# A change to a kernel

A Trainium2 kernel in Tile for eight cores. Each change is traced through the code before it is run; then its result is given, and at the end why.

## The kernel

This version passes the check below. Parts that the changes do not touch are left out, as marked.

~~~python
import ml_dtypes
import numpy as np
import concourse.bass as bass
import concourse.tile as tile
from concourse import mybir
F32 = mybir.dt.float32
BF16 = mybir.dt.bfloat16
ALU = mybir.AluOpType
ACT = mybir.ActivationFunctionType
L = 6
H = 16
T = 256
HB = 34
W = T + HB
NK = T + 33
EPS_LN = 1e-5
INNER = 341
RG = [list(range(8))]
def input_shard_spec():
    return {}
def _tables():
    f = np.arange(32)
# ... lines 23 to 25 left out
    def tab(t, sign):
        t = np.asarray(t, np.float64)
        ang = t[None, :] * inv[:, None]
        s = sc[:, None] ** (sign * (t - 111.0)[None, :] / 16.0)
        r = np.stack([np.cos(ang) * s, -np.sin(ang) * s, np.sin(ang) * s], 1)
        return np.tile(r, (4, 1, 1))
# ... lines 32 to 34 left out
def _masks():
    m = np.zeros((2, 32, 128), np.float32)
    i = np.arange(32)[:, None]
    a = np.arange(64)[None, :]
    m[:, :, 0:64] = np.where((a >= i) & (a <= i + 32), 0.0, -1e30)
    m[0, 0, 64:96] = -1e30
    return np.tile(m, (1, 4, 1))
# ... lines 42 to 45 left out
    def tab(t, sign):
        t = np.asarray(t, np.float64)[:, None]
        s = sc[None, :] ** (sign * (t - 48.0) / 16.0)
        return np.stack([np.cos(t * inv) * s, np.sin(t * inv) * s], 1)
# ... lines 50 to 73 left out
    for cc in range(8):
# ... lines 75 to 88 left out
def kernel(tc, ins, outs):
# ... lines 90 to 93 left out
    with es:
        cp = es.enter_context(tc.tile_pool(name="cp", bufs=1))
        e2 = contextlib.ExitStack()
        wk = e2.enter_context(tc.tile_pool(name="wk", bufs=2))
        wk3 = e2.enter_context(tc.tile_pool(name="wk3", bufs=3))
        ps = e2.enter_context(tc.tile_pool(name="ps", bufs=1, space=bass.MemoryType.PSUM))
        def bankA():
            return ps.tile([128, 512], F32, name="bankA", bufs=2)
        def bankM():
            return ps.tile([128, 512], F32, name="bankM", bufs=2)
        bS = ps.tile([128, 2, 512], F32, name="bS")
        bO = ps.tile([128, 2, 512], F32, name="bO")
        V = nc.vector
        class _Act:
            def __init__(self):
                self.pre = None
                self.seen = []
            def _dep(self, inst, to):
                tc.add_manual_dep(inst.ins, to.ins.name, mybir.DependencyInfo(mybir.DependencyClass.NoSync, mybir.DependencyReason.DATA), reason="function set order")
            def load(self, name):
                p = nc.scalar.preload_act_table_set(name)
                for i in self.seen:
                    self._dep(p, i)
                self.pre, self.seen = p, []
            def _run(self, i, func=None):
                if func in (ACT.Square, ACT.Identity, ACT.Copy):
                    return i
                if self.pre is not None:
                    self._dep(i, self.pre)
                self.seen.append(i)
                return i
            def activation(self, **kw):
                return self._run(nc.scalar.activation(**kw), kw["func"])
            def copy(self, **kw):
                return self._run(nc.scalar.copy(**kw), ACT.Copy)
        S = _Act()
        G = nc.gpsimd
        MM = nc.tensor.matmul
        pid = nc.partition_id()
        half = pid % 2
        slot = (pid // 2) * 2
        x4 = cp.tile([128, 4, 128], BF16, name="x4")
# ... lines 136 to 140 left out
        cbf = cp.tile([128, cn.shape[1]], BF16, name="cbf")
        nc.scalar.dma_start(out=cbf[:], in_=cdram[:, :])
        def C(n):
            o, w = co[n]
            return cbf[:, o:o + w]
        ident = C("ident")
        b32 = C("b32")
        den = C("den")
        ti, te = C("ti"), C("te")
        hmask = C("hmask").rearrange("p (g m) -> p g m", g=8)
        def load(name, shape, ap, eng=None):
            t = cp.tile(shape, BF16, name=name)
            (eng or nc.sync).dma_start(out=t[:], in_=ap)
            return t
        cvec = load("cvec", [128, 1], ins["L0_c"][bass.ds(pid // 2, 1), :].rearrange("o p -> p o"), nc.gpsimd)
        wmod = load("wmod", [128, 768], ins["L0_wmod"][:, :], nc.scalar)
        wa = cp.tile([128, 4, 128], BF16, name="wa")
# ... lines 158 to 160 left out
        rows4 = cp.tile([4, 128], BF16, name="rows4")
        for j, n in enumerate(("bq", "bk", "bv", "bo")):
            nc.sync.dma_start(out=rows4[j:j + 1, :], in_=ins["L0_attn_" + n].rearrange("(o p) -> o p", o=1))
        bvrow = load("bvrow", [1, 128], ins["L0_attn_bv"].rearrange("(o p) -> o p", o=1))
        md = nc.inline_tensor(_masks().astype(ml_dtypes.bfloat16))
        mask = cp.tile([128, 128], BF16, name="mask")
        nc.gpsimd.dma_start(out=mask[:], in_=md[bass.ds(half, 1), :, :].rearrange("o p q -> p (o q)"))
        fl = np.zeros((2, 128, 1), np.float32)
        fl[1] = 1.0
        fd = nc.inline_tensor(fl)
        flag = cp.tile([128, 1], F32, name="flag")
        nc.gpsimd.dma_start(out=flag[:], in_=fd[bass.ds(half, 1), :, :].rearrange("o p q -> p (o q)"))
        r6 = cp.tile([6, 128 * 3 + 682], BF16, name="r6")
        o = 0
        ro = {}
        for n, w in (("ln_g", 128), ("ln_b", 128), ("b2", 128), ("b1", 682)):
            nc.sync.dma_start(out=r6[:, o:o + w], in_=ins["L0_ffn_" + n][:, :])
            ro[n] = o
            o += w
        qs6 = cp.tile([6, 2, 64], BF16, name="qs6")
        for qk, n in enumerate(("q_scale", "k_scale")):
            nc.sync.dma_start(out=qs6[:, qk, :], in_=ins["L0_ffn_" + n][:, :])
        td = nc.inline_tensor(_tables())
        tabf = cp.tile([128, 6 * 256 + 3 * 37], F32, name="tabf")
        wqkv = cp.tile([128, L, 3072], BF16, name="wqkv")
        wo = cp.tile([128, L, 8, 128], BF16, name="wo")
        w1 = cp.tile([128, L, 682], BF16, name="w1")
        w2 = cp.tile([128, L, 3, 128], BF16, name="w2")
        for l in range(L):
            nc.sync.dma_start(out=wqkv[:, l, :], in_=ins["L0_ffn_Wqkv"][l])
            if l == 0:
                nc.sync.dma_start(out=tabf[:], in_=td[:, :])
            nc.sync.dma_start(out=w1[:, l, :], in_=ins["L0_ffn_W1"][l])
            nc.sync.dma_start(out=wo[:, l], in_=ins["L0_ffn_Wo"][l].rearrange("(c r) d -> r c d", r=128))
            nc.sync.dma_start(out=w2[:, l, 0:2, :], in_=ins["L0_ffn_W2"][l, 0:256].rearrange("(c r) d -> r c d", r=128))
            nc.sync.dma_start(out=w2[0:85, l, 2, :], in_=ins["L0_ffn_W2"][l, 256:341])
        tab = tabf[:, 0:1536].rearrange("p (a b) -> p a b", a=6)
        tabh = tabf[:, 1536:].rearrange("p (a b) -> p a b", a=3)
        Vz = [cp.tile([128, 4, 1024], BF16, name="Vz0")]
        epsc = cp.tile([128, 1], F32, name="epsc")
        V.memset(epsc[:], EPS_LN)
        tiny = cp.tile([128, 1], F32, name="tiny")
        V.memset(tiny[:], 2.0 ** -64)
        SET = "natural_log_exp_and_others"
        S.load(SET)
        def modulation(cvec, T_, mps):
            c0 = T_([128, 1], F32, "mc0")
            V.tensor_scalar(out=c0[:], in0=cvec[:], scalar1=-80.0, scalar2=None, op0=ALU.max)
            th = T_([128, 1], F32, "th")
            nc.scalar.activation(out=th[:], in_=c0[:], func=ACT.Exp, scale=-1.0)
            th1 = T_([128, 1], F32, "th1")
            V.tensor_scalar(out=th1[:], in0=th[:], scalar1=1.0, scalar2=None, op0=ALU.add)
            th2 = T_([128, 1], F32, "th2")
            V.reciprocal(out=th2[:], in_=th1[:])
            sc_ = T_([128, 1], BF16, "sc_")
            V.tensor_tensor(out=sc_[:], in0=th2[:], in1=cvec[:], op=ALU.mult)
            for j in range(6):
                MM(mps[:, j:j + 1], lhsT=wmod[:, j * 128:(j + 1) * 128], rhs=sc_[:], start=True, stop=True)
            mod = T_([128, 6], F32, "mod")
            V.tensor_copy(out=mod[:], in_=mps[:, 0:6])
            modp = T_([128, 6], F32, "modp")
            V.tensor_scalar(out=modp[:], in0=mod[:], scalar1=1.0, scalar2=None, op0=ALU.add)
            gsg = T_([128, 6], F32, "gsg")
            V.tensor_scalar(out=gsg[:], in0=mod[:], scalar1=0.0, scalar2=2.0, op0=ALU.is_ge, op1=ALU.mult)
            gab = T_([128, 6], F32, "gab")
            V.scalar_tensor_tensor(out=gab[:], in0=mod[:], scalar=-1.0, in1=mod[:], op0=ALU.mult, op1=ALU.max)
            V.tensor_scalar(out=gab[:], in0=gab[:], scalar1=0.25, scalar2=None, op0=ALU.max)
            gg = T_([128, 6], F32, "gg")
            V.scalar_tensor_tensor(out=gg[:], in0=gsg[:], scalar=-1.0, in1=gab[:], op0=ALU.add, op1=ALU.mult)
            return mod, modp, gg
        mod, modp, gg = modulation(cvec, lambda sh, dt, n: cp.tile(sh, dt, name=n), bankA())
        sa, ca, ga = mod[:, 0:1], modp[:, 1:2], gg[:, 2:3]
        sb, cb, gb = mod[:, 3:4], modp[:, 4:5], gg[:, 5:6]
        hT = cp.tile([128, 512], BF16, name="hT")
        xT = cp.tile([128, W], F32, name="xT")
        ph = bankA()
        px = bankA()
        mv = cp.tile([128, 4, V.BN_AGGR_DIM], F32, name="mv")
        lg = cp.tile([128, 4], F32, name="lg")
        rs = cp.tile([128, 4], F32, name="rs")
        for j in range(4):
            sn = wk.tile([128, V.BN_STATS_DIM], F32, name="sn")
            V.bn_stats(out=sn[:], in_=x4[:, j, :])
            V.bn_aggr(out=mv[:, j, :], in_=sn[:])
        S.activation(out=lg[:], in_=mv[:, :, 1], func=ACT.Ln, bias=epsc[:])
        S.activation(out=rs[:], in_=lg[:], func=ACT.Exp, scale=-0.5)
        for j in range(4):
            xn = wk.tile([128, 128], BF16, name="xn")
            V.tensor_scalar(out=xn[:], in0=x4[:, j, :], scalar1=mv[:, j, 0:1], scalar2=rs[:, j:j + 1], op0=ALU.subtract, op1=ALU.mult)
            MM(ph[:, j * 128:(j + 1) * 128], lhsT=xn[:], rhs=ident, start=True, stop=True)
            MM(px[:, j * 128:(j + 1) * 128], lhsT=x4[:, j, :], rhs=ident, start=True, stop=True)
        S.activation(out=hT[:], in_=ph[:], func=ACT.Identity, scale=ca, bias=sa)
        wps = bankA()
        for j in range(4):
            MM(wps[:, j * 128:(j + 1) * 128], lhsT=wa[:, j, :], rhs=ident, start=True, stop=True)
        wT = cp.tile([128, 4, 128], BF16, name="wT")
        V.tensor_copy(out=wT[:], in_=wps[:].rearrange("p (a b) -> p a b", a=4))
        aps_ = bankM()
        MM(aps_[:, 0:4], lhsT=rows4[:], rhs=ident[0:4, 0:4], start=True, stop=True)
        veca = cp.tile([128, 4], F32, name="veca")
        V.tensor_copy(out=veca[:], in_=aps_[:, 0:4])
        onesr = cp.tile([1, 128], BF16, name="onesr")
        V.memset(onesr[:], 1.0)
        MM(aps_[:, 128:256], lhsT=onesr[:], rhs=bvrow[:], start=True, stop=True)
        bvr = cp.tile([128, 128], F32, name="bvr")
        V.tensor_copy(out=bvr[:], in_=aps_[:, 128:256])
        gbo = cp.tile([128, 1], F32, name="gbo")
        V.tensor_tensor(out=gbo[:], in0=veca[:, 3:4], in1=ga, op=ALU.mult)
        V.tensor_scalar(out=xT[:], in0=px[:, 222:512], scalar1=gbo[:], scalar2=None, op0=ALU.add)
        big = wk.tile([128, 8192], BF16, name="big", bufs=1)
        wbd = big[:, 4096:5120].rearrange("p (a b) -> p a b", a=16)
        bmask = C("bmask")
        V.tensor_tensor(out=wbd, in0=wrf[:].unsqueeze(1).to_broadcast([128, 16, 64]),
                        in1=bmask.unsqueeze(2).to_broadcast([128, 16, 64]), op=ALU.mult)
        wbf = big[:, 4096:5120]
        kps = bankA()
        MM(kps[:], lhsT=wT[:, 1, :], rhs=hT[:], start=True, stop=True)
        kT = cp.tile([128, 512], BF16, name="kT")
        V.tensor_scalar(out=kT[:], in0=kps[:], scalar1=veca[:, 1:2], scalar2=None, op0=ALU.add)
        ksq = cp.tile([128, 512], BF16, name="ksq")
        S.activation(out=ksq[:], in_=kps[:], func=ACT.Square, bias=veca[:, 1:2])
        eps_ = bankM()
        for j in range(4):
            MM(eps_[:, j * 16:(j + 1) * 16], lhsT=ksq[:, j * 128:(j + 1) * 128], rhs=bmask, start=True, stop=True)
        va = cp.tile([128, 4, 144], BF16, name="va")
        S.activation(out=va[:, :, 128:144], in_=eps_[:, 0:64].rearrange("p (a b) -> p a b", a=4), func=ACT.Exp, scale=-0.5)
        vp = bankA()
        for j in range(4):
            MM(vp[:, j * 128:(j + 1) * 128], lhsT=hT[:, j * 128:(j + 1) * 128], rhs=wT[:, 2, :], start=True, stop=True)
        vt = cp.tile([128, 4, 128], BF16, name="vt")
        V.tensor_tensor(out=vt[:], in0=vp[:].rearrange("p (a b) -> p a b", a=4), in1=bvr[:].unsqueeze(1).to_broadcast([128, 4, 128]), op=ALU.add)
        V.tensor_tensor(out=va[:, :, 0:128].rearrange("p a (h d) -> p a h d", h=16), in0=vt[:].rearrange("p a (h d) -> p a h d", h=16),
                        in1=va[:, :, 128:144].unsqueeze(3).to_broadcast([128, 4, 16, 8]), op=ALU.mult)
        alpha = big[:, 0:4096].rearrange("p (a b) -> p a b", a=4)
        for j in range(4):
            for hh in range(2):
                lp = bankM()
                MM(lp[:], lhsT=kT[:, j * 128:(j + 1) * 128], rhs=wbf[:, hh * 512:(hh + 1) * 512], start=True, stop=True)
                S.activation(out=alpha[:, j, hh * 512:(hh + 1) * 512], in_=lp[:], func=ACT.Exp)
        qps = bankA()
        MM(qps[:, 0:W], lhsT=wT[:, 0, :], rhs=hT[:, 222:512], start=True, stop=True)
        qT = cp.tile([128, W], BF16, name="qT")
        V.tensor_scalar(out=qT[:], in0=qps[:, 0:W], scalar1=veca[:, 0:1], scalar2=None, op0=ALU.add)
        vps = bankA()
        col = 0
        place = {}
# ... lines 307 to 310 left out
        CH = [(0, 128), (128, 128), (256, 85)]
# ... lines 312 to 317 left out
        vec = cp.tile([128, col], F32, name="vec")
        b1c = place["b1", 0, 0]
        V.tensor_copy(out=vec[:, 0:b1c], in_=vps[:, 0:b1c])
        lnb16 = cp.tile([128, 6], BF16, name="lnb16")
        V.tensor_copy(out=lnb16[:], in_=vps[:, place["ln_b"]:place["ln_b"] + 6])
        def b1v(t):
            return t[:, b1c:b1c + 36].rearrange("p (a c l) -> p a c l", a=2, c=3)
# ... lines 325 to 327 left out
        qr6 = cp.tile([6, 2, 2, 4, 32], BF16, name="qr6")
# ... lines 329 to 334 left out
        scal = cp.tile([128, L, 2, 2], F32, name="scal")
        V.tensor_copy(out=scal[:], in_=sps[:, 0:24].rearrange("p (k x l) -> p l k x", k=2, x=2))
        def vcol(key, l):
            return vec[:, place[key] + l: place[key] + l + 1]
        D = cp.tile([128, 8], F32, name="D")
        Db = cp.tile([128, 8], BF16, name="Db")
        nbd = big[:, 6144:7168].rearrange("p (a b) -> p a b", a=8)
        dbd = big[:, 7168:8192].rearrange("p (a b) -> p a b", a=8)
        phi = wk.tile([128, 8, W], BF16, name="phi", tag="KR")
# ... lines 344 to 354 left out
        V.tensor_copy(out=Db[:], in_=D[:])
# ... lines 356 to 364 left out
        rza = cp.tile([128, 1], F32, name="rza")
        V.reciprocal(out=rza[:], in_=za[:, 0:1])
        zfs = cp.tile([128, W], F32, name="zfs")
        V.tensor_scalar(out=rza[:], in0=rza[:], scalar1=2.0 ** -24, scalar2=None, op0=ALU.mult)
        V.tensor_scalar(out=zfs[:], in0=zf[:, 0:W], scalar1=1e-6 * 2.0 ** -24, scalar2=None, op0=ALU.mult)
        V.scalar_tensor_tensor(out=zfs[:], in0=dn[:, 0:W], scalar=rza[:], in1=zfs[:], op0=ALU.mult, op1=ALU.add)
        S.activation(out=zfs[:], in_=zfs[:], func=ACT.Ln)
        rdn = cp.tile([128, W], F32, name="rdn")
        S.activation(out=rdn[:], in_=zfs[:], func=ACT.Exp, scale=-1.0)
        ctx = cp.tile([128, W], BF16, name="ctx")
        V.scalar_tensor_tensor(out=ctx[:], in0=nm[:, 0:W], scalar=rza[:], in1=rdn[:], op0=ALU.mult, op1=ALU.mult)
        op_ = bankA()
        MM(op_[:, 0:W], lhsT=wT[:, 3, :], rhs=ctx[:], start=True, stop=True)
        AXX = mybir.AxisListType.X
        def chk_a():
            w2s = cp.tile([128, 64], BF16, name="w2s")
# ... lines 381 to 383 left out
            mxs = cp.tile([128, 3], F32, name="mxs")
            V.memset(mxs[:], 0.0)
            V.tensor_reduce(out=mxs[:, 0:1], in_=va[:, :, 128:144], axis=mybir.AxisListType.XY, op=ALU.min)
            V.tensor_reduce(out=mxs[0:64, 1:2], in_=wn[0:64, 0:16], axis=AXX, op=ALU.max)
            V.tensor_reduce(out=mxs[:, 2:3], in_=zfc[:], axis=AXX, op=ALU.max, apply_absolute_value=True)
            ok = cp.tile([128, 1], F32, name="ok")
            V.tensor_scalar(out=ok[:], in0=mxs[:, 0:1], scalar1=9e-27, scalar2=None, op0=ALU.is_ge)
            V.scalar_tensor_tensor(out=ok[:], in0=mxs[:, 1:2], scalar=53.0, in1=ok[:], op0=ALU.is_le, op1=ALU.mult)
            V.scalar_tensor_tensor(out=ok[:], in0=mxs[:, 2:3], scalar=42.6, in1=ok[:], op0=ALU.is_le, op1=ALU.mult)
            V.scalar_tensor_tensor(out=ok[:], in0=zac[:], scalar=1e9, in1=ok[:], op0=ALU.is_le, op1=ALU.mult)
            V.scalar_tensor_tensor(out=ok[:], in0=zac[:], scalar=1e-9, in1=ok[:], op0=ALU.is_ge, op1=ALU.mult)
            return ok
        zfc = cp.tile([128, W], F32, name="zfc")
        S.activation(out=zfc[:], in_=zf[:, 0:W], func=ACT.Ln, scale=2.0 ** -24)
        zac = cp.tile([128, 1], F32, name="zac")
        V.tensor_copy(out=zac[:], in_=za[:, 0:1])
        x1b = cp.tile([128, W], BF16, name="x1b")
        V.scalar_tensor_tensor(out=x1b[:], in0=op_[:, 0:W], scalar=ga, in1=xT[:], op0=ALU.mult, op1=ALU.add)
        x1 = cp.tile([128, W], F32, name="x1")
        V.scalar_tensor_tensor(out=x1[:], in0=op_[:, 0:W], scalar=ga, in1=xT[:], op0=ALU.mult, op1=ALU.add)
        def lnorm(src, src_bf, n, out_fn):
            cps = bankM()
            MM(cps[:, 0:n], lhsT=C("cen"), rhs=src_bf, start=True, stop=True)
            mp = cps if n <= 256 else bankA()
            MM(mp[:, 512 - n:512], lhsT=C("mean"), rhs=src_bf, start=True, stop=True)
            sq = wk.tile([128, W], BF16, name="sqln")
            S.activation(out=sq[:, 0:n], in_=cps[:, 0:n], func=ACT.Square)
            xc = wk.tile([128, W], F32, name="xc", bufs=1)
            V.tensor_tensor(out=xc[:, 0:n], in0=src, in1=mp[:, 512 - n:512], op=ALU.subtract)
            MM(cps[:, 0:n], lhsT=C("mean"), rhs=sq[:, 0:n], start=True, stop=True)
            S.activation(out=cps[:, 0:n], in_=cps[:, 0:n], func=ACT.Ln, bias=epsc[:])
            rstd = wk.tile([128, W], F32, name="rstd", bufs=1)
            S.activation(out=rstd[:, 0:n], in_=cps[:, 0:n], func=ACT.Exp, scale=-0.5)
            out_fn(xc[:, 0:n], rstd[:, 0:n])
        ysh = cp.tile([128, T + 1], F32, name="ysh")
        ysb = wk.tile([128, W], BF16, name="ysb")
        V.memset(ysh[0:64, T:T + 1], 0.0)
        V.memset(ysb[0:64, W - 1:W], 0.0)
        sbf = cp.tile([128, 1], F32, name="sbf")
        V.tensor_tensor(out=sbf[:], in0=flag[:], in1=sb, op=ALU.mult)
        def fin0(xc, rstd):
            t_ = wk.tile([128, W], F32, name="t_", bufs=1)
            V.scalar_tensor_tensor(out=t_[:], in0=xc, scalar=cb, in1=rstd, op0=ALU.mult, op1=ALU.mult)
            V.tensor_scalar(out=ysb[0:64, 33:W - 1], in0=t_[0:64, HB:W], scalar1=sb[0:64], scalar2=None, op0=ALU.add)
            V.tensor_scalar(out=ysb[64:128, HB:W], in0=t_[64:128, HB:W], scalar1=sb[64:128], scalar2=None, op0=ALU.add)
            V.tensor_scalar(out=t_[:, 0:HB], in0=t_[:, 0:HB], scalar1=flag[:], scalar2=sbf[:], op0=ALU.mult, op1=ALU.add)
            G.tensor_copy(out=ysb[0:64, 0:33], in_=t_[0:64, 1:HB])
            G.tensor_copy(out=ysb[64:128, 0:HB], in_=t_[64:128, 0:HB])
            S.activation(out=ysh[0:64, 0:T], in_=t_[0:64, HB:W], func=ACT.Identity, bias=sb[0:64])
            S.activation(out=ysh[64:128, 1:T + 1], in_=t_[64:128, HB:W], func=ACT.Identity, bias=sb[64:128])
        lnorm(x1[:], x1b[:], W, fin0)
        b1f = cp.tile([128, 36], F32, name="b1f")
        def b1prep(l):
            bp = bankM()
            for part in range(2):
                for ci, (c0, cw) in enumerate(CH):
                    k = part * 3 + ci
                    MM(bp[0:cw, k:k + 1], lhsT=w1[:, l, part * INNER + c0: part * INNER + c0 + cw], rhs=lnb16[:, l:l + 1], start=True, stop=True)
            bo_ = b1f[:, l * 6:l * 6 + 6].rearrange("p (a c) -> p a c", a=2)
            bi_ = bp[:, 0:6].rearrange("p (a c) -> p a c", a=2)
            V.tensor_tensor(out=bo_[:, :, 0:2], in0=bi_[:, :, 0:2], in1=b1v(vec)[:, :, 0:2, l], op=ALU.add)
            V.tensor_tensor(out=bo_[0:85, :, 2], in0=bi_[0:85, :, 2], in1=b1v(vec)[0:85, :, 2, l], op=ALU.add)
        GSET = "gelu_and_others"
        Vz.append(cp.tile([128, 4, 1024], BF16, name="Vz1"))
        st = [dict() for _ in range(L + 1)]
        st[0]["ysb"] = ysb
        x1g = cp.tile([128, T], F32, name="x1g")
        gb2 = cp.tile([128, 1], F32, name="gb2")
        xo = cp.tile([128, T], BF16, name="xo")
        mine = [cp.tile([128, 264], BF16, name="mine0"), cp.tile([128, 128], BF16, name="mine1")]
        every = [None, None]
        def finish(c, fin):
            t0, n = FC[c]
            V.scalar_tensor_tensor(out=xo[:, t0:t0 + n], in0=fin, scalar=gb, in1=x1g[:, t0:t0 + n], op0=ALU.mult, op1=ALU.add)
            tp = bankM()
            m = mine[c]
            if c == 0:
                MM(tp[:, 0:128], lhsT=xo[:, 0:128], rhs=ident, start=True, stop=True)
                MM(tp[0:1, 128:256], lhsT=xo[:, 128:129], rhs=ident, start=True, stop=True)
                V.tensor_copy(out=m[:, 0:128], in_=tp[:, 0:128])
                V.tensor_copy(out=m[0:1, 128:256], in_=tp[0:1, 128:256])
            else:
                MM(tp[0:127, 0:128], lhsT=xo[:, 129:256], rhs=ident, start=True, stop=True)
                V.tensor_copy(out=m[0:127, :], in_=tp[0:127, 0:128])
            w = 264 - 136 * c
            ev = wk.tile([128, 8, w], BF16, name="ev", tag="KR")
            every[c] = ev
            with tc.collective(replica_groups=RG, shared_outs=[ev[:]], sems=1) as cc:
                (recv,) = cc.sems
                inc = cc.remote_dma_broadcast_einops(ev[:], m[:], remote_sem=recv, repeat="R p f -> S p R f")
                cc.wait_inc(recv, inc, acquire=[ev[:]])
            od = out.rearrange("b s d -> (b s) d").rearrange("(r t) d -> t r d", r=8)
            if c == 0:
                nc.sync.dma_start(out=od[0:128], in_=ev[:, :, 0:128])
                nc.scalar.dma_start(out=od[128:129], in_=ev[0:1, :, 128:256])
            else:
                nc.sync.dma_start(out=od[129:256], in_=ev[0:127])
        def prep(l):
            E = V if l == 0 else G
            wp = wk.tile([128, 2, 4, 2, 128], BF16, name="wp")
            tl = wk.tile([128, 2, 4, 256], BF16, name="tl")
            th_ = wk.tile([128, 4, 37], BF16, name="th_")
            for qk in (1, 0):
                for X in range(2):
                    E.tensor_copy(out=wp[:, qk, :, X, :].rearrange("p g (h f) -> p g h f", h=4),
                                  in_=wqkv[:, l, qk * 1024:(qk + 1) * 1024].rearrange("p (g h x f) -> p g h x f", g=4, h=4, x=2)[:, :, :, X, :])
            for qk in (1, 0):
                sX = scal[:, l, qk, :].unsqueeze(2)
                sR = scal[:, l, qk, ::-1].unsqueeze(2)
                G.tensor_tensor(out=tl[:, qk, 0:2, :], in0=tab[:, qk * 3:qk * 3 + 1, :].to_broadcast([128, 2, 256]), in1=sX.to_broadcast([128, 2, 256]), op=ALU.mult)
                G.tensor_tensor(out=tl[:, qk, 2:4, :], in0=tab[:, qk * 3 + 1:qk * 3 + 3, :], in1=sR.to_broadcast([128, 2, 256]), op=ALU.mult)
                h0, hn = (0, 35) if qk else (35, 2)
                G.tensor_tensor(out=th_[:, 0:2, h0:h0 + hn], in0=tabh[:, 0:1, h0:h0 + hn].to_broadcast([128, 2, hn]), in1=sX.to_broadcast([128, 2, hn]), op=ALU.mult)
                G.tensor_tensor(out=th_[:, 2:4, h0:h0 + hn], in0=tabh[:, 1:3, h0:h0 + hn], in1=sR.to_broadcast([128, 2, hn]), op=ALU.mult)
            d = st[l]
            d["wp"], d["tl"], d["th"] = wp, tl, th_
            d["KR"] = wk.tile([128, 4, 2, NK], BF16, name="KR", tag="KR")
            d["QR"] = wk.tile([128, 4, 2, T], BF16, name="QR")
        TC = [(2, 128), (130, 126)]
        FC = [(0, 129), (129, 127)]
        def QK(l, c, gp, qk):
            d = st[l]
            t0, n = TC[c]
            pa = bankA()
            pv = pa[:].rearrange("p (x t) -> p x t", x=2)[:, :, 0:2 * n]
            for gi in range(2):
                for X in range(2):
                    MM(pv[:, X, gi * n:(gi + 1) * n], lhsT=d["wp"][:, qk, gp * 2 + gi, X, :], rhs=d["ysb"][:, 33 + t0:33 + t0 + n], start=True, stop=True)
            raw = wk3.tile([128, 2, 256], BF16, name="raw")
            S.copy(out=raw[:, :, 0:2 * n], in_=pv)
            sq = wk3.tile([128, 2, 256], BF16, name="sq")
            V.tensor_tensor(out=sq[:, :, 0:2 * n], in0=raw[:, :, 0:2 * n], in1=raw[:, :, 0:2 * n], op=ALU.mult)
            nps = bankM()
            nv = nps[:, 0:2 * n]
            for X in range(2):
                MM(nv, lhsT=b32, rhs=sq[:, X, 0:2 * n], start=(X == 0), stop=(X == 1))
            S.activation(out=nv, in_=nv, func=ACT.Ln, scale=2.0 ** 24, bias=tiny[:])
            rr = wk3.tile([128, 256], BF16, name="rr")
            S.activation(out=rr[:, 0:2 * n], in_=nv, func=ACT.Exp, scale=-0.5)
            V.tensor_scalar(out=rr[:, 0:2 * n], in0=rr[:, 0:2 * n], scalar1=1e12 * 2.0 ** -12, scalar2=None, op0=ALU.min)
            p1 = wk3.tile([128, 2, 256], BF16, name="p1")
            p2 = wk3.tile([128, 2, 256], BF16, name="p2")
            def v4(t):
                return t[:, :, 0:2 * n].rearrange("p x (g t) -> p x g t", g=2)
            dst = d["KR"][:, gp * 2:gp * 2 + 2, :, 33 + t0:33 + t0 + n] if qk else d["QR"][:, gp * 2:gp * 2 + 2, :, t0:t0 + n]
            tb = d["tl"][:, qk, :, t0:t0 + n]
            (G if qk else V).tensor_tensor(out=v4(p1), in0=v4(raw), in1=tb[:, 0:2, :].unsqueeze(2).to_broadcast([128, 2, 2, n]), op=ALU.mult)
            V.tensor_tensor(out=v4(p2), in0=v4(raw[:, ::-1, :]), in1=tb[:, 2:4, :].unsqueeze(2).to_broadcast([128, 2, 2, n]), op=ALU.mult)
            V.tensor_tensor(out=p2[:, :, 0:2 * n], in0=p1[:, :, 0:2 * n], in1=p2[:, :, 0:2 * n], op=ALU.add)
            V.tensor_tensor(out=dst.rearrange("p g x t -> p x g t"), in0=v4(p2),
                            in1=rr[:, 0:2 * n].rearrange("p (g t) -> p g t", g=2).unsqueeze(1).to_broadcast([128, 2, 2, n]), op=ALU.mult)
        def VV(l, b, hh, eng):
            pv = bankA()
            for par in range(2):
                k0 = 1 + 32 * (2 * b + par)
                MM(pv[par * 64:par * 64 + 64, :], lhsT=st[l]["ysb"][:, k0:k0 + 64], rhs=wqkv[:, l, 2048 + hh * 512:2048 + (hh + 1) * 512],
                   start=True, stop=True, tile_position=(0, par * 64))
            dst = Vz[l % 2][:, b, hh * 512:(hh + 1) * 512]
            if eng:
                V.tensor_copy(out=dst, in_=pv[:])
            else:
                S.copy(out=dst, in_=pv[:])
        def HL(l):
# ... lines 547 to 553 left out
            sqh = wk.tile([128, 4, 2, 37], BF16, name="sqh")
# ... lines 555 to 559 left out
            lnh = wk.tile([128, 4, 37], F32, name="lnh")
            S.activation(out=lnh[:], in_=nv, func=ACT.Ln, scale=2.0 ** 24, bias=tiny[:])
            rh = wk.tile([128, 4, 37], BF16, name="rh")
            S.activation(out=rh[:], in_=lnh[:], func=ACT.Exp, scale=-0.5)
            kh = wk.tile([128, 4, 2, 37], BF16, name="kh")
            for X in range(2):
                V.scalar_tensor_tensor(out=kh[:, :, X, :], in0=rh[:], scalar=1e12 * 2.0 ** -12, in1=pv[:, :, X, :], op0=ALU.min, op1=ALU.mult)
            h1 = wk.tile([128, 4, 2, 37], BF16, name="h1")
            h2 = wk.tile([128, 4, 2, 37], BF16, name="h2")
            V.tensor_tensor(out=h1[:], in0=kh[:], in1=d["th"][:, 0:2, :].unsqueeze(1).to_broadcast([128, 4, 2, 37]), op=ALU.mult)
            V.tensor_tensor(out=h2[:], in0=kh[:, :, ::-1, :], in1=d["th"][:, 2:4, :].unsqueeze(1).to_broadcast([128, 4, 2, 37]), op=ALU.mult)
            V.tensor_tensor(out=d["KR"][:, :, :, 0:35], in0=h1[:, :, :, 0:35], in1=h2[:, :, :, 0:35], op=ALU.add)
            V.tensor_tensor(out=d["QR"][:, :, :, 0:2], in0=h1[:, :, :, 35:37], in1=h2[:, :, :, 35:37], op=ALU.add)
        def AS(l, c, gp, pr):
# ... lines 574 to 576 left out
            for par in range(2):
                for e in range(2):
# ... lines 579 to 581 left out
                    if last is not None:
                        tc.add_manual_dep(m_.ins, last.ins.name, mybir.DependencyInfo(mybir.DependencyClass.NoSync, mybir.DependencyReason.DATA), reason="bank flags")
# ... lines 584 to 587 left out
            for gi in range(2):
                for j in range(2):
                    for X in range(2):
                        for par in range(2):
                            for e in range(2):
# ... lines 593 to 595 left out
                                o_ = h0 + gi * 64 + j * 32
                                m_ = MM(bS[par * 64:par * 64 + 64, e, o_:o_ + 32], lhsT=d["KR"][r, gp * 2 + gi, X, 1 + t0:65 + t0],
                                        rhs=d["QR"][r, gp * 2 + gi, X, t0:32 + t0], start=False, stop=(X == 1), skip_group_check=True, tile_position=(hp * 32, par * 64))
            st[0]["lastS"] = m_
            pt = wk3.tile([128, 2, 128], BF16, name="pt")
            S.activation(out=pt[:], in_=bS[:, :, h0:h0 + 128], func=ACT.Exp, scale=8.0)
            d["pt", c, gp, pr] = pt
        def AR(l, c, gp, pr):
            d = st[l]
            pt = d["pt", c, gp, pr]
            if gp == 0 and pr == 0:
                d["on", c] = wk.tile([128, 2, 4, 128], BF16, name="on")
            h0 = pr * 256
            for par in range(2):
                for e in range(2):
                    MM(bO[e * 64:e * 64 + 64, par, h0 + 128:h0 + 256], lhsT=den[par * 64:par * 64 + 64, 0:64], rhs=pt[par * 64:par * 64 + 64, e, :],
                       start=True, stop=True, tile_position=(par * 64, e * 64))
            for gi in range(2):
                for j in range(2):
                    for par in range(2):
                        for e in range(2):
                            hd = (gp * 2 + gi) * 4 + pr * 2 + e
                            o_ = gi * 64 + j * 32
                            MM(bO[e * 64:e * 64 + 64, par, h0 + o_:h0 + o_ + 32], lhsT=Vz[l % 2][par * 64:par * 64 + 64, 2 * c + j, hd * 64:hd * 64 + 64],
                               rhs=pt[par * 64:par * 64 + 64, e, o_:o_ + 32], start=True, stop=True, tile_position=(par * 64, e * 64))
            dn_ = bO[:, :, h0 + 128:h0 + 256]
            u = l * 8 + c * 4 + gp * 2 + pr
            for e in range(2):
                m_ = MM(bS[:, e, 128 + 2 * u:130 + 2 * u], lhsT=pt[:, e, :], rhs=C("sel"), start=True, stop=True, skip_group_check=True)
                tc.add_manual_dep(m_.ins, st[0]["lastS"].ins.name, mybir.DependencyInfo(mybir.DependencyClass.NoSync, mybir.DependencyReason.DATA), reason="bank flags")
            st[0]["lastS"] = m_
            S.activation(out=dn_, in_=dn_, func=ACT.Ln)
            rd = wk.tile([128, 2, 128], BF16, name="rd")
            S.activation(out=rd[:], in_=dn_, func=ACT.Exp, scale=-1.0)
            V.tensor_tensor(out=d["on", c][:, pr, gp * 2:gp * 2 + 2, :].rearrange("p g (j r t) -> p r (g j) t", j=2, r=2),
                            in0=bO[:, :, h0:h0 + 128].rearrange("p r (g t) -> p r g t", g=4),
                            in1=rd[:].rearrange("p r (g t) -> p r g t", g=4), op=ALU.mult)
        def FFa(l, c):
# ... lines 634 to 636 left out
            on = d["on", c]
            ap_ = bankM()
            for k in range(8):
                MM(ap_[:, 0:n], lhsT=wo[:, l, k, :], rhs=on[:, k % 2, k // 2, :], start=(k == 0), stop=(k == 7))
# ... lines 641 to 643 left out
            if c == 1:
                mx = wk.tile([128, 16], BF16, name="mx")
                G.memset(mx[:], 0.0)
                G.tensor_copy(out=mx[64:128, 0:1], in_=ysh[64:128, 256:257])
                mr = wk.tile([128, 8, 16], BF16, name="mr")
                with tc.collective(replica_groups=RG, shared_outs=[mr[:]], sems=1) as cc:
                    (recv,) = cc.sems
                    inc = cc.remote_dma_broadcast_einops(mr[:], mx[:], remote_sem=recv, repeat="R p f -> S p R f")
                    cc.wait_inc(recv, inc, acquire=[mr[:]])
                G.tensor_scalar(out=ysh[64:128, 0:1], in0=mr[64:128, bass.ds(slot, 1), 0:1].rearrange("p o f -> p (o f)"), scalar1=flag[64:128], scalar2=None, op0=ALU.mult)
            f0, fn = FC[c]
            y2 = wk.tile([128, 129], BF16, name="y2")
            V.tensor_copy(out=y2[:, 0:fn], in_=ysh[:, f0:f0 + fn])
            if l == L - 1 and c == 0:
                mm = wk.tile([128, 2], F32, name="mm")
                dall = bS[:, :, 128:128 + 16 * L]
                V.tensor_reduce(out=mm[:, 0:1], in_=dall, axis=mybir.AxisListType.XY, op=ALU.max)
                V.tensor_reduce(out=mm[:, 1:2], in_=dall, axis=mybir.AxisListType.XY, op=ALU.min)
                V.scalar_tensor_tensor(out=okA[:], in0=mm[:, 0:1], scalar=2.0 ** 60, in1=okA[:], op0=ALU.is_le, op1=ALU.mult)
                V.scalar_tensor_tensor(out=okA[:], in0=mm[:, 1:2], scalar=2.0 ** -60, in1=okA[:], op0=ALU.is_ge, op1=ALU.mult)
                V.tensor_scalar(out=mine[0][:, 256:257], in0=okA[:], scalar1=-1.0, scalar2=1.0, op0=ALU.mult, op1=ALU.add)
            if l == L - 1:
                tl_ = slice(f0, f0 + fn)
                V.scalar_tensor_tensor(out=x1g[0:64, tl_], in0=ysh[0:64, tl_], scalar=gb[0:64], in1=x1g[0:64, tl_], op0=ALU.mult, op1=ALU.add)
                V.scalar_tensor_tensor(out=x1g[64:128, tl_], in0=ysh[64:128, f0 + 1:f0 + fn + 1], scalar=gb[64:128], in1=x1g[64:128, tl_], op0=ALU.mult, op1=ALU.add)
            xh = wk.tile([128, 129], BF16, name="xhf")
            d["xh", c] = xh
            def fin1(xc, rstd):
                V.scalar_tensor_tensor(out=xh[:, 0:fn], in0=xc, scalar=vcol("ln_g", l), in1=rstd, op0=ALU.mult, op1=ALU.mult)
            lnorm(ysh[:, f0:f0 + fn], y2[:, 0:fn], fn, fin1)
        def FFb(l, c):
            d = st[l]
            t0, n = FC[c]
            xh = d["xh", c]
            S.load(GSET)
            pg = bankA()
            pa = bankA()
            for ci, (c0, cw) in enumerate(CH):
                MM(pg[0:cw, ci * n:(ci + 1) * n], lhsT=w1[:, l, INNER + c0:INNER + c0 + cw], rhs=xh[:, 0:n], start=True, stop=True)
            for ci, (c0, cw) in enumerate(CH):
                MM(pa[0:cw, ci * n:(ci + 1) * n], lhsT=w1[:, l, c0:c0 + cw], rhs=xh[:, 0:n], start=True, stop=True)
            ags = []
            for ci, (c0, cw) in enumerate(CH):
                ge = wk3.tile([128, 129], F32, name="ge")
                S.activation(out=ge[0:cw, 0:n], in_=pg[0:cw, ci * n:(ci + 1) * n], func=ACT.Gelu, bias=b1f[0:cw, l * 6 + 3 + ci:l * 6 + 4 + ci])
                ag = wk3.tile([128, 129], BF16, name="ag")
                V.scalar_tensor_tensor(out=ag[0:cw, 0:n], in0=pa[0:cw, ci * n:(ci + 1) * n], scalar=b1f[0:cw, l * 6 + ci:l * 6 + 1 + ci], in1=ge[0:cw, 0:n], op0=ALU.add, op1=ALU.mult)
                ags.append(ag)
            fin = bankM()[:, 0:n]
            for ci, (c0, cw) in enumerate(CH):
                MM(fin, lhsT=w2[0:cw, l, ci, :], rhs=ags[ci][0:cw, 0:n], start=(ci == 0), stop=(ci == 2))
            if l < L - 1 or c == 1:
                S.load(SET)
            if l == L - 1:
                finish(c, fin)
                return
            b2c = vcol("b2", l)
            V.scalar_tensor_tensor(out=ysh[64:128, t0 + 1:t0 + n + 1], in0=fin[64:128, :], scalar=b2c[64:128], in1=ysh[64:128, t0 + 1:t0 + n + 1], op0=ALU.add, op1=ALU.add)
            V.scalar_tensor_tensor(out=ysh[0:64, t0:t0 + n], in0=fin[0:64, :], scalar=b2c[0:64], in1=ysh[0:64, t0:t0 + n], op0=ALU.add, op1=ALU.add)
            if c == 1:
                st[l + 1]["ysb"] = wk.tile([128, W], BF16, name="ysb")
            yb = st[l + 1]["ysb"]
            if c == 0:
                V.tensor_copy(out=yb[:, 34:163], in_=ysh[:, 1:130])
                G.tensor_copy(out=yb[0:64, 33:34], in_=ysh[0:64, 0:1])
            else:
                V.tensor_copy(out=yb[:, 163:290], in_=ysh[:, 130:257])
                hr = wk.tile([128, 8, 34], BF16, name="hr")
                d["hr"] = hr
                with tc.collective(replica_groups=RG, shared_outs=[hr[:]], sems=1) as cc:
                    (recv,) = cc.sems
                    inc = cc.remote_dma_broadcast_einops(hr[:], yb[:, 256:290], remote_sem=recv, repeat="R p f -> S p R f")
                    cc.wait_inc(recv, inc, acquire=[hr[:]])
                hsl = hr[:, bass.ds(slot, 1), :].rearrange("p o f -> p (o f)")
                G.tensor_scalar(out=yb[:, 0:33], in0=hsl[:, 0:33], scalar1=flag[:], scalar2=None, op0=ALU.mult)
                G.tensor_scalar(out=yb[64:128, 33:34], in0=hsl[64:128, 33:34], scalar1=flag[64:128], scalar2=None, op0=ALU.mult)
        prep(0)
        V.tensor_tensor(out=gb2[:], in0=gb, in1=vcol("b2", L - 1), op=ALU.mult)
        G.tensor_scalar(out=x1g[:], in0=x1[:, HB:W], scalar1=gb2[:], scalar2=None, op0=ALU.add)
        G.memset(mine[0][:], 0.0)
        G.memset(mine[1][:], 0.0)
        for qk in (1, 0):
            QK(0, 1, 0, qk)
        QK(0, 1, 1, 1)
        QK(0, 1, 1, 0)
        VV(0, 3, 0, 0)
        VV(0, 3, 1, 1)
        for l in range(L):
            nx = l + 1 < L
            QK(l, 0, 0, 1)
            QK(l, 0, 0, 0)
            VV(l, 2, 0, 0)
            VV(l, 2, 1, 0)
# ... lines 737 to 760 left out
            if l == 0:
                okA = chk_a()
            if nx:
                prep(l + 1)
# ... lines 765 to 769 left out
                QK(l + 1, 1, 0, 1)
            FFa(l, 0)
            if nx:
                QK(l + 1, 1, 0, 0)
                QK(l + 1, 1, 1, 1)
            FFb(l, 0)
            if nx:
                QK(l + 1, 1, 1, 0)
            if nx:
                VV(l + 1, 3, 0, 0)
                VV(l + 1, 3, 1, 1)
        bps = bankM()
        MM(bps[0:1, 0:8], lhsT=C("den")[:, 0:1], rhs=every[0][:, :, 256], start=True, stop=True)
        nbad = cp.tile([1, 1], mybir.dt.int32, name="nbad")
        with nc.allow_low_precision("a count"):
            V.tensor_reduce(out=nbad[:], in_=bps[0:1, 0:8], axis=AXX, op=ALU.add)
        rv = nc.values_load(nbad[0:1, 0:1], min_val=0, max_val=1024)
        def fallback():
            fp = fs.enter_context(tc.tile_pool(name="fp", bufs=1))
            pf = fs.enter_context(tc.tile_pool(name="pf", bufs=1, space=bass.MemoryType.PSUM))
            A = nc.scalar
            XY = mybir.AxisListType.XY
            cnt = [0]
            def P():
                return pf.tile([128, 512], F32, name="fA", bufs=4)
            def P2():
                return pf.tile([128, 2, 512], F32, name="fB", bufs=2)
            def F(shape, dt=F32, name=None):
                cnt[0] += 1
                return fp.tile(shape, dt, name=name or "f%d" % cnt[0])
            def bc(ap, d, shape):
                return ap.unsqueeze(d).to_broadcast(shape)
# ... lines 802 to 807 left out
            mkd = nc.inline_tensor(mks)
            nc.sync.dma_start(out=ropo[:], in_=tqd[:, :, :])
            nc.sync.dma_start(out=ropp[:], in_=tkd[:, :, :])
            nc.sync.dma_start(out=mkt[:], in_=mkd[:, :, :])
            wbd = F([128, 16, 64], BF16)
            bmask = C("bmask")
# ... lines 814 to 873 left out
            with tc.For_i(0, 4, 1) as b:
# ... lines 875 to 994 left out
                def fin0_(xc, r):
                    V.scalar_tensor_tensor(out=xc[:], in0=xc[:], scalar=fcb, in1=r[:], op0=ALU.mult, op1=ALU.mult)
                    V.tensor_scalar(out=yf[0:64, 0:512], in0=xc[0:64], scalar1=fsb[0:64], scalar2=None, op0=ALU.add)
                    V.tensor_scalar(out=yf[64:128, 1:513], in0=xc[64:128], scalar1=fsb[64:128], scalar2=None, op0=ALU.add)
                    V.tensor_copy(out=yb[:, 32:545], in_=yf[:])
                ln_fm(x1f[:], x1h[:], fin0_)
                with tc.For_i(0, L, 1) as l:
# ... lines 1002 to 1012 left out
                    with tc.For_i(0, 4, 1) as i:
# ... lines 1014 to 1017 left out
                        def proj(cols, n, w0):
                            t = P2()
                            for hh in range(2):
                                MM(t[0:n, hh, :], lhsT=yi[:, cols], rhs=wl[:, w0 + hh * 512:w0 + (hh + 1) * 512], start=True, stop=True)
                            return t
# ... lines 1023 to 1035 left out
                        for c in range(8):
# ... lines 1037 to 1048 left out
                            V.tensor_tensor(out=sm[:], in0=sp[:, :, 0:160], in1=bc(mk[:], 1, [128, 2, 160]), op=ALU.add)
                            V.tensor_reduce(out=mx_[:], in_=sm[:], axis=AXX, op=ALU.max)
                            V.tensor_tensor(out=sm[:], in0=sm[:], in1=bc(mx_[:], 2, [128, 2, 160]), op=ALU.subtract)
                            A.activation(out=sm[:], in_=sm[:], func=ACT.Exp, scale=8.0)
                            V.tensor_reduce(out=mx_[:], in_=sm[:], axis=AXX, op=ALU.add)
                            V.reciprocal(out=mx_[:], in_=mx_[:])
                            pb = F([128, 2, 160], BF16, "fpb")
# ... lines 1056 to 1065 left out
                            for e in range(2):
                                h_ = slice((2 * c + e) * 64, (2 * c + e) * 64 + 64)
                                MM(t[e * 64:e * 64 + 64, 0:128], lhsT=vo_[:, h_], rhs=po[:, e * 128:(e + 1) * 128], start=True, stop=False, tile_position=(0, e * 64))
                                MM(t[e * 64:e * 64 + 64, 0:128], lhsT=vp_[:, h_], rhs=pp_[:, e * 128:(e + 1) * 128], start=False, stop=True, tile_position=(0, e * 64))
                            V.tensor_copy(out=onf[:, c, :], in_=t[:, 0:128])
                        t = P()
                        for c in range(8):
                            MM(t[:, 0:128], lhsT=wol[:, c, :], rhs=onf[:, c, :], start=(c == 0), stop=(c == 7))
                        V.tensor_tensor(out=yf[0:64, bass.ds(i * 128, 128)], in0=t[0:64, 0:128], in1=yf[0:64, bass.ds(i * 128, 128)], op=ALU.add)
                        V.tensor_tensor(out=yf[64:128, bass.ds(i * 128 + 1, 128)], in0=t[64:128, 0:128], in1=yf[64:128, bass.ds(i * 128 + 1, 128)], op=ALU.add)
                    V.tensor_copy(out=x1h[:], in_=yf[:, 0:512])
                    xhf_ = F([128, 512], BF16, "fxh")
                    def finf(xc, r):
                        V.scalar_tensor_tensor(out=xhf_[:], in0=xc[:], scalar=lv[:, 0:1], in1=r[:], op0=ALU.mult, op1=ALU.mult)
# ... lines 1080 to 1093 left out
                    V.scalar_tensor_tensor(out=yf[0:64, 0:512], in0=t[0:64, :], scalar=lv[0:64, 1:2], in1=yf[0:64, 0:512], op0=ALU.add, op1=ALU.add)
                    V.scalar_tensor_tensor(out=yf[64:128, 1:513], in0=t[64:128, :], scalar=lv[64:128, 1:2], in1=yf[64:128, 1:513], op0=ALU.add, op1=ALU.add)
                    V.tensor_copy(out=yb[:, 32:545], in_=yf[:])
                xof = F([128, 512], BF16, "fxo")
                V.scalar_tensor_tensor(out=xof[0:64], in0=yf[0:64, 0:512], scalar=fgb[0:64], in1=x1f[0:64], op0=ALU.mult, op1=ALU.add)
                V.scalar_tensor_tensor(out=xof[64:128], in0=yf[64:128, 1:513], scalar=fgb[64:128], in1=x1f[64:128], op0=ALU.mult, op1=ALU.add)
                t = P()
                for j in range(4):
                    MM(t[:, j * 128:(j + 1) * 128], lhsT=xof[:, j * 128:(j + 1) * 128], rhs=ident, start=True, stop=True)
                ot = F([128, 4, 128], BF16, "fot")
                V.tensor_copy(out=ot[:], in_=t[:].rearrange("p (j d) -> p j d", j=4))
                nc.sync.dma_start(out=out[bass.ds(b, 1), :, :].rearrange("o (j p) d -> p (o j) d", p=128), in_=ot[:])
        e2.close()
        with tc.If(rv > 0):
            with contextlib.ExitStack() as fs:
                fallback()
~~~

## The check

Each version is built for the chip and then run in the instruction-level simulator with its race detector on. The run must end, and the outputs must be finite and agree with the reference within bounds. A version can fail by a data race, a semaphore race, a deadlock, NaN or inf, wrong values, a read of memory that it has not written, or a refusal by the build. The simulator fills memory that was never written with NaN and refuses most reads of bytes that still belong to an earlier tile. Tile gives a tile its slot at its first write; tiles of one tag take their slots in the order in which the code first writes them, while other ready work may be reordered; a deadlock over slots is found when the kernel is built.

## Change 1, to the kernel above

~~~diff
--- before.py
+++ after.py
@@ -228,9 +228,6 @@
             gg = T_([128, 6], F32, "gg")
             V.scalar_tensor_tensor(out=gg[:], in0=gsg[:], scalar=-1.0, in1=gab[:], op0=ALU.add, op1=ALU.mult)
             return mod, modp, gg
-        mod, modp, gg = modulation(cvec, lambda sh, dt, n: cp.tile(sh, dt, name=n), bankA())
-        sa, ca, ga = mod[:, 0:1], modp[:, 1:2], gg[:, 2:3]
-        sb, cb, gb = mod[:, 3:4], modp[:, 4:5], gg[:, 5:6]
         hT = cp.tile([128, 512], BF16, name="hT")
         xT = cp.tile([128, W], F32, name="xT")
         ph = bankA()
@@ -249,6 +246,9 @@
             V.tensor_scalar(out=xn[:], in0=x4[:, j, :], scalar1=mv[:, j, 0:1], scalar2=rs[:, j:j + 1], op0=ALU.subtract, op1=ALU.mult)
             MM(ph[:, j * 128:(j + 1) * 128], lhsT=xn[:], rhs=ident, start=True, stop=True)
             MM(px[:, j * 128:(j + 1) * 128], lhsT=x4[:, j, :], rhs=ident, start=True, stop=True)
+        mod, modp, gg = modulation(cvec, lambda sh, dt, n: cp.tile(sh, dt, name=n), bankA())
+        sa, ca, ga = mod[:, 0:1], modp[:, 1:2], gg[:, 2:3]
+        sb, cb, gb = mod[:, 3:4], modp[:, 4:5], gg[:, 5:6]
         S.activation(out=hT[:], in_=ph[:], func=ACT.Identity, scale=ca, bias=sa)
         wps = bankA()
         for j in range(4):
@@ -450,7 +450,7 @@
         x1g = cp.tile([128, T], F32, name="x1g")
         gb2 = cp.tile([128, 1], F32, name="gb2")
         xo = cp.tile([128, T], BF16, name="xo")
-        mine = [cp.tile([128, 264], BF16, name="mine0"), cp.tile([128, 128], BF16, name="mine1")]
+        mine = [cp.tile([128, 256], BF16, name="mine0"), cp.tile([128, 128], BF16, name="mine1")]
         every = [None, None]
         def finish(c, fin):
             t0, n = FC[c]
@@ -465,18 +465,18 @@
             else:
                 MM(tp[0:127, 0:128], lhsT=xo[:, 129:256], rhs=ident, start=True, stop=True)
                 V.tensor_copy(out=m[0:127, :], in_=tp[0:127, 0:128])
-            w = 264 - 136 * c
-            ev = wk.tile([128, 8, w], BF16, name="ev", tag="KR")
+            w = 256 - 128 * c
+            if c == 1:
+                ev = wk.tile([128, 8, w], BF16, name="ev", tag="KR")[:]
+            else:
+                ev = Vz[L % 2][:].rearrange("p a (b d) -> p (a b) d", d=256)[:, 0:8, :]
             every[c] = ev
-            with tc.collective(replica_groups=RG, shared_outs=[ev[:]], sems=1) as cc:
+            with tc.collective(replica_groups=RG, shared_outs=[ev], sems=1) as cc:
                 (recv,) = cc.sems
-                inc = cc.remote_dma_broadcast_einops(ev[:], m[:], remote_sem=recv, repeat="R p f -> S p R f")
-                cc.wait_inc(recv, inc, acquire=[ev[:]])
+                inc = cc.remote_dma_broadcast_einops(ev, m[:], remote_sem=recv, repeat="R p f -> S p R f")
+                cc.wait_inc(recv, inc, acquire=[ev])
             od = out.rearrange("b s d -> (b s) d").rearrange("(r t) d -> t r d", r=8)
-            if c == 0:
-                nc.sync.dma_start(out=od[0:128], in_=ev[:, :, 0:128])
-                nc.scalar.dma_start(out=od[128:129], in_=ev[0:1, :, 128:256])
-            else:
+            if c == 1:
                 nc.sync.dma_start(out=od[129:256], in_=ev[0:127])
         def prep(l):
             E = V if l == 0 else G
@@ -654,14 +654,6 @@
             f0, fn = FC[c]
             y2 = wk.tile([128, 129], BF16, name="y2")
             V.tensor_copy(out=y2[:, 0:fn], in_=ysh[:, f0:f0 + fn])
-            if l == L - 1 and c == 0:
-                mm = wk.tile([128, 2], F32, name="mm")
-                dall = bS[:, :, 128:128 + 16 * L]
-                V.tensor_reduce(out=mm[:, 0:1], in_=dall, axis=mybir.AxisListType.XY, op=ALU.max)
-                V.tensor_reduce(out=mm[:, 1:2], in_=dall, axis=mybir.AxisListType.XY, op=ALU.min)
-                V.scalar_tensor_tensor(out=okA[:], in0=mm[:, 0:1], scalar=2.0 ** 60, in1=okA[:], op0=ALU.is_le, op1=ALU.mult)
-                V.scalar_tensor_tensor(out=okA[:], in0=mm[:, 1:2], scalar=2.0 ** -60, in1=okA[:], op0=ALU.is_ge, op1=ALU.mult)
-                V.tensor_scalar(out=mine[0][:, 256:257], in0=okA[:], scalar1=-1.0, scalar2=1.0, op0=ALU.mult, op1=ALU.add)
             if l == L - 1:
                 tl_ = slice(f0, f0 + fn)
                 V.scalar_tensor_tensor(out=x1g[0:64, tl_], in0=ysh[0:64, tl_], scalar=gb[0:64], in1=x1g[0:64, tl_], op0=ALU.mult, op1=ALU.add)
@@ -671,6 +663,20 @@
             def fin1(xc, rstd):
                 V.scalar_tensor_tensor(out=xh[:, 0:fn], in0=xc, scalar=vcol("ln_g", l), in1=rstd, op0=ALU.mult, op1=ALU.mult)
             lnorm(ysh[:, f0:f0 + fn], y2[:, 0:fn], fn, fin1)
+            if l == L - 1:
+                mm = wk.tile([128, 2], F32, name="mm")
+                d0, d1 = (0, 16 * L - 8) if c == 1 else (16 * L - 16, 16 * L)
+                dall = bS[:, :, 128 + d0:128 + d1]
+                V.tensor_reduce(out=mm[:, 0:1], in_=dall, axis=mybir.AxisListType.XY, op=ALU.max)
+                V.tensor_reduce(out=mm[:, 1:2], in_=dall, axis=mybir.AxisListType.XY, op=ALU.min)
+                V.scalar_tensor_tensor(out=okA[:], in0=mm[:, 0:1], scalar=2.0 ** 60, in1=okA[:], op0=ALU.is_le, op1=ALU.mult)
+                V.scalar_tensor_tensor(out=okA[:], in0=mm[:, 1:2], scalar=2.0 ** -60, in1=okA[:], op0=ALU.is_ge, op1=ALU.mult)
+                if c == 0:
+                    V.tensor_scalar(out=fmine[:, 0:1], in0=okA[:], scalar1=-1.0, scalar2=1.0, op0=ALU.mult, op1=ALU.add)
+                    with tc.collective(replica_groups=RG, shared_outs=[fall[:]], sems=1) as cc:
+                        (recv,) = cc.sems
+                        inc = cc.remote_dma_broadcast_einops(fall[:], fmine[:], remote_sem=recv, repeat="R p f -> S p R f")
+                        cc.wait_inc(recv, inc, acquire=[fall[:]])
         def FFb(l, c):
             d = st[l]
             t0, n = FC[c]
@@ -721,6 +727,9 @@
         V.tensor_tensor(out=gb2[:], in0=gb, in1=vcol("b2", L - 1), op=ALU.mult)
         G.tensor_scalar(out=x1g[:], in0=x1[:, HB:W], scalar1=gb2[:], scalar2=None, op0=ALU.add)
         G.memset(mine[0][:], 0.0)
+        fmine = cp.tile([128, 16], BF16, name="fmine")
+        fall = cp.tile([128, 8, 16], BF16, name="fall")
+        G.memset(fmine[:], 0.0)
         G.memset(mine[1][:], 0.0)
         for qk in (1, 0):
             QK(0, 1, 0, qk)
@@ -779,7 +788,7 @@
                 VV(l + 1, 3, 0, 0)
                 VV(l + 1, 3, 1, 1)
         bps = bankM()
-        MM(bps[0:1, 0:8], lhsT=C("den")[:, 0:1], rhs=every[0][:, :, 256], start=True, stop=True)
+        MM(bps[0:1, 0:8], lhsT=C("den")[:, 0:1], rhs=fall[:, :, 0], start=True, stop=True)
         nbad = cp.tile([1, 1], mybir.dt.int32, name="nbad")
         with nc.allow_low_precision("a count"):
             V.tensor_reduce(out=nbad[:], in_=bps[0:1, 0:8], axis=AXX, op=ALU.add)
@@ -1103,7 +1112,14 @@
                 ot = F([128, 4, 128], BF16, "fot")
                 V.tensor_copy(out=ot[:], in_=t[:].rearrange("p (j d) -> p j d", j=4))
                 nc.sync.dma_start(out=out[bass.ds(b, 1), :, :].rearrange("o (j p) d -> p (o j) d", p=128), in_=ot[:])
+                o4 = ot[:].rearrange("p (a x) d -> p a x d", x=2)
+                ev = every[0]
+                V.tensor_copy(out=ev[:, bass.ds(b * 2, 2), 0:128], in_=o4[:, :, 0, :])
+                V.tensor_copy(out=ev[0:1, bass.ds(b * 2, 2), 128:256], in_=o4[0:1, :, 1, :])
         e2.close()
-        with tc.If(rv > 0):
+        with tc.If(rv >= 0, preferred_fallthrough_block=False):
             with contextlib.ExitStack() as fs:
                 fallback()
+        od = out.rearrange("b s d -> (b s) d").rearrange("(r t) d -> t r d", r=8)
+        nc.sync.dma_start(out=od[0:128], in_=every[0][:, :, 0:128])
+        nc.scalar.dma_start(out=od[128:129], in_=every[0][0:1, :, 128:256])
~~~

### Trace

1. The hunks in order.
- The `modulation(...)` call, with its `bankA()` argument, moves below the loop that fills `ph` and `px`.
- `mine0` shrinks from 264 to 256 columns.
- In `finish`, the c == 0 receive buffer becomes a view of `Vz[0]`, and its two output DMAs are removed.
- In `FFa`, the check of `bS` moves below `lnorm`, splits into two column ranges, and gains a collective into `fall`.
- `fmine` and `fall` are added in `cp`.
- The `bps` matmul reads `fall`.
- The fallback writes `every[0]`.
- The condition becomes `rv >= 0`, and the output DMAs follow it.

2. Modulation, slots. `bankA` is `ps.tile([128, 512], F32, name="bankA", bufs=2)`, so two slots serve every tile of that tag. The new order of first writes is:
- `MM(ph[:, j * 128:(j + 1) * 128], ...)` at j = 0, which takes the first slot;
- `MM(px[:, j * 128:(j + 1) * 128], ...)` at j = 0, which takes the second slot;
- `MM(mps[:, j:j + 1], ...)` at j = 0 inside `modulation`, which needs a third tile.
Trips j = 1, 2 and 3 of the transposing loop write the same two tiles. After that loop, `ph` and `px` are both live.

3. Which readers end `ph` and `px`? The only printed reader of `ph` is `S.activation(out=hT[:], in_=ph[:], func=ACT.Identity, scale=ca, bias=sa)`. Its `ca` is `modp[:, 1:2]` and its `sa` is `mod[:, 0:1]`. `mod` is filled by `V.tensor_copy(out=mod[:], in_=mps[:, 0:6])`, and `modp` is computed from `mod`. So `ph` is released only after the six matmuls into `mps`.

4. `px` is read by `V.tensor_scalar(out=xT[:], in0=px[:, 222:512], scalar1=gbo[:], ...)`. `gbo` is `veca[:, 3:4]` times `ga`, and `ga` is `gg[:, 2:3]`. `gg` comes from `gsg` and `gab`, both computed from `mod`, which again comes from `mps`. So `px` too waits on `mps`. In addition, `veca` needs `aps_`, a `bankM` tile, which adds no release of `bankA`.

5. Could `mps` take its slot first, since its inputs `wmod` and `sc_` do not depend on `ph`? Ready work may be reordered, but tiles of one tag are first written in code order, and code order now puts `ph` and `px` ahead. Could an earlier `bankA` tile leave a third slot? No, since `bufs=2` is a fixed count. Before the change `mps` came first and was released by the copy into `mod`, after which `ph` and `px` could fill the two slots. The cycle is now closed: `mps` needs the slot of `ph` or `px`, and both releases need a value read out of `mps`. No printed line evacuates either tile earlier, and the stretch from the `ph` allocation to the `xT` line is printed in full.

6. Is the moved call otherwise sound? `sa`, `ca`, `ga`, `sb`, `cb` and `gb` are all first used below the new place. The `Exp` in `modulation` goes through `nc.scalar.activation` with no dependency on the table preload, as it did. Names raise no problem here.

7. `mine0` at 256 columns: the c == 0 copies write `m[:, 0:128]` and `m[0:1, 128:256]`, and the rest is zeroed by `G.memset(mine[0][:], 0.0)`. The flag column 256 is no longer written, because `fmine[:, 0:1]` holds it. Width w = 256 - 0 = 256 matches, and for c == 1 it is 128, as for `mine1`.

8. The `Vz` view: `Vz[L % 2]` is `Vz[0]`, [128, 4, 1024]. Rearranged with d=256 it is [128, 16, 256], and `[:, 0:8, :]` covers 2048 elements, the first two b planes. Layer 5 uses `Vz[1]`, and layer 4's reads of `Vz[0]` precede in program order. Could a peer's write land while this core still reads layer 4's values? The buffer is named in `shared_outs` and in `acquire`, so the collective carries it as a shared output, whose ready signal stands for the earlier local reads. For c == 1 the local `ev` is already an access pattern through `[:]`, so `ev[0:127]` is valid.

9. The split of `bS`: units are u = l*8 + c*4 + gp*2 + pr, two columns each. For l = 5, c = 0 gives columns 80 to 87 and c = 1 gives 88 to 95. The c == 1 range is 0 to 87 and the c == 0 range is 80 to 95. Together they cover 96 columns. Whether `AR(5, 0, ...)` comes before `FFa(5, 1)` lies in the omitted lines of the main loop, so whether columns 80 to 87 are written by then is left undecided.

10. `fmine` and `fall`: `G.memset(fmine[:], 0.0)` precedes the main loop, column 0 is written from `okA`, and the broadcast fills all eight [128, 16] slices. `rhs=fall[:, :, 0]` is [128, 8] against `bps[0:1, 0:8]`, which matches. Growth is 32 + 256 bytes per partition, against 16 saved in `mine0`.

11. The fallback tail: `ot` is [128, 4, 128], and `o4` splits its j as (a, x). For batch b, ranks 2b and 2b+1 take x = 0 into columns 0:128, and token 128 (x = 1, partition 0) goes into row 0, columns 128:256. Both agree with `od[0:128]` and `od[128:129]`. `every[0]` lies in `cp`, so `e2.close()` does not release it. The condition `rv >= 0` is always met with `min_val=0`, so the fallback always runs and supplies a full answer. The final DMAs then write the same values over rows already written; both touch `out`, which Tile tracks as a write after a write.

12. Weighing. The wait of `mps` on a `bankA` slot exists on every schedule, because the order within the tag is fixed and both holders depend on `mod`. It is met at build time, ahead of anything the simulator could show. The undecided columns of step 9 rank below it. The forecast is a slot deadlock among `ph`, `px` and `mps`.

Verdict before the run: it deadlocks (chance of passing: 3 in 100).

### Result

The version deadlocked.

~~~text
concourse.bass_interp.DeadlockException: Deadlock detected!
Tile mx_3025 (needed by I-3026, InstMemset from kernel.py::646) is waiting for a slot of tag 'mx' (without tag= or offset=, a tile's tag is its name) of pool 'wk' (bufs=2); all of that tag's slots are held by mx_1171, mx_2106.
Tile bankA_233 (needed by I-244, InstMatmult from kernel.py::218) is waiting for a slot of tag 'bankA' (without tag= or offset=, a tile's tag is its name) of pool 'ps' (bufs=2); all of that tag's slots are held by bankA_198, bankA_199.
Tile wp_2260 (needed by I-2263, InstTensorCopy from kernel.py::488) is waiting for a slot of tag 'wp' (without tag= or offset=, a tile's tag is its name) of pool 'wk' (bufs=2); all of that tag's slots are held by wp_1341, wp_547.
If the tiles on a line above must be live at the same time, raise bufs= for their tag or give some of them another tag.
Core 0, ins I-245, InstMatmult from kernel.py::218 deadlocked waiting for instruction I-244, InstMatmult from kernel.py::218 to start in instruction I-245
Core 0, ins I-246, InstMatmult from kernel.py::218 deadlocked waiting for instruction I-244, InstMatmult from kernel.py::218 to start in instruction I-246
Core 0, ins I-248, InstMatmult from kernel.py::218 deadlocked waiting for instruction I-246, InstMatmult from kernels/tile_own_e
~~~

## Trying a fix

Step 5 found this cycle: bankA_233 is `mps`, needed by matmul I-244 at kernel.py::218; holders bankA_198 and bankA_199 are `ph` and `px`. Core 0's I-245, I-246 and I-248 queue behind it. A free `bankM` slot keeps the moved call.

~~~diff
--- before.py
+++ after.py
@@ -247,5 +247,5 @@
             MM(ph[:, j * 128:(j + 1) * 128], lhsT=xn[:], rhs=ident, start=True, stop=True)
             MM(px[:, j * 128:(j + 1) * 128], lhsT=x4[:, j, :], rhs=ident, start=True, stop=True)
-        mod, modp, gg = modulation(cvec, lambda sh, dt, n: cp.tile(sh, dt, name=n), bankA())
+        mod, modp, gg = modulation(cvec, lambda sh, dt, n: cp.tile(sh, dt, name=n), bankM())
         sa, ca, ga = mod[:, 0:1], modp[:, 1:2], gg[:, 2:3]
         sb, cb, gb = mod[:, 3:4], modp[:, 4:5], gg[:, 5:6]
~~~

`mps` becomes the first `bankM` tile and ends at the copy into `mod`; `aps_` takes the second slot, so `hT` and then `xT` can release `ph` and `px`. Both tags keep two banks and the space total stays the same. The main remaining risk is one the deadlock hid: the c == 1 check reads columns 80 to 87 of layer 5, which may not be written yet, as the order lies in left-out lines. The always-taken fallback is a smaller risk. Chance of passing: 66 in 100.

The patched version read memory that it had not written, or went out of bounds.

~~~text
concourse.bass_interp.WorkerFailure: Worker process crashed during simulation: 1 (exit code 1), 2 (exit code 1), 3 (exit code 1), 4 (exit code 1), 5 (exit code 1), 6 (exit code 1), 7 (exit code 1), 8 (exit code 1)
Worker 1 raised RuntimeError: Attempt to read data for psum tensor bS_106 (id: 1) accessed memory that's partially uninitialized
(The other workers' errors are in this exception's `raised`, and on stderr.)
~~~

### A second try, on top of the first

The first fault is gone: the run passes the build, and a second fault that the deadlock hid now shows. Worker 1 reads `bS_106` partially uninitialized. `AR` writes two columns per unit from 128 + 2 * u, with u = l*8 + c*4 + gp*2 + pr. For l = 5, c = 0 is u = 40 to 43, offsets 80 to 87, and c = 1 is offsets 88 to 95. The moved check at c == 1 reads offsets 0 to 87 (`16 * L - 8` is 88), so it takes in the c = 0 units. Likely `FFa(5, 1)` runs before all of those, since the loop's left-out lines hold it and `FFa(l, 0)` comes late. Ending the first range at `16 * L - 16`, 80, leaves layers 0 to 4; the c == 0 range, 80 to 95, still covers the rest, so no column goes unchecked.

~~~diff
--- before.py
+++ after.py
@@ -666,5 +666,5 @@
             if l == L - 1:
                 mm = wk.tile([128, 2], F32, name="mm")
-                d0, d1 = (0, 16 * L - 8) if c == 1 else (16 * L - 16, 16 * L)
+                d0, d1 = (0, 16 * L - 16) if c == 1 else (16 * L - 16, 16 * L)
                 dall = bS[:, :, 128 + d0:128 + d1]
                 V.tensor_reduce(out=mm[:, 0:1], in_=dall, axis=mybir.AxisListType.XY, op=ALU.max)
~~~

Offsets 0 to 79 were written by layers 0 to 4, and the kernel before the change already read all 96 at `FFa(5, 0)`, so both ranges should now hold written values only. They meet at 80 without a gap. No slot or space is added. What remains is what the abort hid: the receive into the `Vz` view, the fallback that always runs and its writes into `every[0]`, and the rewrite of `out`. These look sound in the printed lines. Chance of passing: 79 in 100.

The patched version passed the check.

The run passed; the patched version was not run on a chip. The patch cures both faults for the check: `mps` takes a free `bankM` slot, and the first range ends at offset 79. Offsets 80 to 87 are then checked only at c == 0, whose range already covered them. The placing of `FFa(5, 1)` remains a guess at left-out lines. Putting the call back above `ph` would also break the cycle but give up the move.

## Why change 1 failed

Two rules decide. The first is the slot rule given with the check: tiles of one tag take slots in code order, so a tile must not wait behind holders whose release needs its own value. Before the change the call stood above `ph` and `px`, and the copy into `mod` freed its slot. The message also lists waits for `mx` and `wp` slots; they went away when only the bank of `mps` was changed, so they followed from this cycle.

The second is the rule against reading unwritten memory. A check moved to an earlier point may cover only columns whose writers come before it. Before the change all 96 columns were read once, at `FFa(5, 0)`, the later of the two points. At c == 1 the range may end where layer 4's columns end; the c == 0 range takes the rest.

On a chip. The build stops while the instructions are being ordered, so no program exists and nothing reaches a chip.

The trace in hindsight. The forecast was right. Steps 2 to 5 decided it, and they hold. Step 9 left open whether columns 80 to 87 are written before the first check reads them, and step 12 ranked that below the deadlock. The first try's run bears on it: with the deadlock gone, a read of `bS` met unwritten memory, and narrowing the c == 1 range to columns 0 to 79 let the patched version pass. Step 8 rests partly on a guess about what the collective's ready signal covers; the patched version ran that code and passed, but no run tested that hunk alone. The fallback that always runs overwrites the output columns of `every[0]` before the final DMAs read them, so the pass does not show that the values received into the view were right.

To carry over. When a block that allocates a pool tile is moved below other tiles of the same tag, count the tiles live at its new place against `bufs`, and check whether the readers that release them need a value that the moved block computes. When a check is split and part of it runs earlier, limit that part to what is written by then.
